# Edge-run staging in the preparation stage: three DRAM run tables merged into one interleaved table, with one indirect gather per group and a relocated SBUF landing area

A Trainium2 kernel in raw Bass, reviewed for correctness before it was run.

## The reference

~~~python
import numpy as np
import jax
import jax.numpy as jnp
def _softmax(x, axis=-1):
    return jax.nn.softmax(x, axis=axis)
def _gelu(x):
    return jax.nn.gelu(x, approximate=True)
def _silu(x):
    return jax.nn.silu(x)
def _sigmoid(x):
    return jax.nn.sigmoid(x)
def _layernorm(x, axis=-1, eps=1e-05):
    m = jnp.mean(x, axis=axis, keepdims=True)
    v = jnp.var(x, axis=axis, keepdims=True)
    return (x - m) / jnp.sqrt(v + eps)
def _scatter_add(tgt, idx, src, axis=0):
    return tgt.at[idx].add(src)
def _segment_sum(src, seg, n):
    return jax.ops.segment_sum(src, seg, n)
kernel_name = 'mk_gnn_resnorm_d4_gnn_r16_121b8e'
def setup_inputs(seed: int=0):
    np.random.seed(seed)
    _w = jnp.asarray
    def _rec_inputs():
        import jax
        import jax.numpy as jnp
        _gk = jax.random.key(seed)
        x = -0.000202 + 1 * jax.random.normal(jax.random.fold_in(_gk, 1), (6250, 128), jnp.float32)
        src = jax.random.randint(jax.random.fold_in(_gk, 2), (100000,), 0, 6250, jnp.int32)
        dst = jax.random.randint(jax.random.fold_in(_gk, 3), (100000,), 0, 6250, jnp.int32)
        _o = jnp.argsort(dst, stable=True)
        src = src[_o]
        dst = dst[_o]
        edge_weight = jax.random.uniform(jax.random.fold_in(_gk, 12), (100000,), jnp.float32, 0.0, 0.999999)
        return (x, src, dst, edge_weight)
    x, src, dst, edge_weight = _rec_inputs()
    def _L0_gnn_setup():
        import jax, jax.numpy as jnp
        import numpy as np
        NEG_SLOPE = 0.2
        EPS = 1e-16
        key = jax.random.key(seed)
        ks = jax.random.split(key, 6)
        N, F, H, C, E = (3125, 128, 8, 16, 37500)
        node_features = jax.random.normal(ks[0], (N, F), dtype=jnp.float32)
        edge_index = jax.random.randint(ks[1], (2, E), 0, N, dtype=jnp.int64)
        W = jax.random.normal(ks[2], (F, H * C), dtype=jnp.float32) * (1.0 / np.sqrt(F))
        att_src = jax.random.normal(ks[3], (H, C), dtype=jnp.float32)
        att_dst = jax.random.normal(ks[4], (H, C), dtype=jnp.float32)
        bias = jnp.zeros((H * C,), dtype=jnp.float32)
        return {'node_features': node_features, 'edge_index': edge_index, 'W': W, 'att_src': att_src, 'att_dst': att_dst, 'bias': bias}
    _L0_gnn_all = _L0_gnn_setup()
    _L0_gnn_in = {k: v for k, v in _L0_gnn_all.items() if k in ('W', 'att_src', 'att_dst', 'bias')}
    del _L0_gnn_all
    def _L1_gnn_setup():
        import jax, jax.numpy as jnp
        import numpy as np
        N = 6250
        E = 40000
        IN, HID, OUT = (128, 256, 128)
        def _glorot(key, shape):
            fan_in, fan_out = (shape[0], shape[1])
            lim = (6.0 / (fan_in + fan_out)) ** 0.5
            return jax.random.uniform(key, shape, jnp.float32, -lim, lim)
        key = jax.random.key(seed)
        ks = jax.random.split(key, 8)
        x = jax.random.normal(ks[0], (N, IN), jnp.float32)
        edge_index = jax.random.randint(ks[1], (2, E), 0, N, jnp.int64)
        w0a = _glorot(ks[2], (IN, HID))
        b0a = jnp.zeros((HID,), jnp.float32)
        w0b = _glorot(ks[3], (HID, HID))
        b0b = jnp.zeros((HID,), jnp.float32)
        w1a = _glorot(ks[4], (HID, HID))
        b1a = jnp.zeros((HID,), jnp.float32)
        w1b = _glorot(ks[5], (HID, HID))
        b1b = jnp.zeros((HID,), jnp.float32)
        w2a = _glorot(ks[6], (HID, OUT))
        b2a = jnp.zeros((OUT,), jnp.float32)
        w2b = _glorot(ks[7], (OUT, OUT))
        b2b = jnp.zeros((OUT,), jnp.float32)
        return dict(x=x, edge_index=edge_index, w0a=w0a, b0a=b0a, w0b=w0b, b0b=b0b, w1a=w1a, b1a=b1a, w1b=w1b, b1b=b1b, w2a=w2a, b2a=b2a, w2b=w2b, b2b=b2b)
    _L1_gnn_all = _L1_gnn_setup()
    _L1_gnn_in = {k: v for k, v in _L1_gnn_all.items() if k in ('w0a', 'b0a', 'w0b', 'b0b', 'w1a', 'b1a', 'w1b', 'b1b', 'w2a', 'b2a', 'w2b', 'b2b')}
    del _L1_gnn_all
    def _L2_gnn_setup():
        import jax, jax.numpy as jnp
        import numpy as np
        N = 6250
        E = 100000
        D_IN = 128
        D_OUT = 128
        HEADS = 4
        C = D_OUT // HEADS
        NEG_SLOPE = 0.2
        EPS_SOFTMAX = 1e-16
        EPS_LN = 1e-05
        def _gat_edge_conv(x, src, dst, W, att_src, att_dst, gat_bias, skip_W, skip_b, ln_g, ln_b):
            n = x.shape[0]
            h = (x @ W).reshape(n, HEADS, C)
            a_s = jnp.einsum('nhc,hc->nh', h, att_src)
            a_d = jnp.einsum('nhc,hc->nh', h, att_dst)
            e = jax.nn.leaky_relu(a_s[src] + a_d[dst], NEG_SLOPE)
            m = jax.ops.segment_max(e, dst, num_segments=n)
            p = jnp.exp(e - m[dst])
            z = jax.ops.segment_sum(p, dst, num_segments=n)
            alpha = p / (z[dst] + EPS_SOFTMAX)
            msg = h[src] * alpha[:, :, None]
            out = jax.ops.segment_sum(msg, dst, num_segments=n)
            out = out.reshape(n, HEADS * C) + gat_bias
            out = out + x @ skip_W + skip_b
            mu = out.mean(-1, keepdims=True)
            var = ((out - mu) ** 2).mean(-1, keepdims=True)
            return (out - mu) * jax.lax.rsqrt(var + EPS_LN) * ln_g + ln_b
        key = jax.random.key(seed)
        ks = jax.random.split(key, 10)
        x = jax.random.normal(ks[0], (N, D_IN), dtype=jnp.float32)
        edge_index = jax.random.randint(ks[1], (2, E), 0, N, dtype=jnp.int64)
        s = 1.0 / np.sqrt(D_IN)
        W = jax.random.normal(ks[2], (D_IN, HEADS * C), dtype=jnp.float32) * s
        att_src = jax.random.normal(ks[3], (HEADS, C), dtype=jnp.float32) * (1.0 / np.sqrt(C))
        att_dst = jax.random.normal(ks[4], (HEADS, C), dtype=jnp.float32) * (1.0 / np.sqrt(C))
        gat_bias = jax.random.normal(ks[5], (D_OUT,), dtype=jnp.float32) * 0.02
        skip_W = jax.random.normal(ks[6], (D_IN, D_OUT), dtype=jnp.float32) * s
        skip_b = jax.random.normal(ks[7], (D_OUT,), dtype=jnp.float32) * 0.02
        ln_g = jnp.ones((D_OUT,), dtype=jnp.float32)
        ln_b = jnp.zeros((D_OUT,), dtype=jnp.float32)
        return {'x': x, 'edge_index': edge_index, 'W': W, 'att_src': att_src, 'att_dst': att_dst, 'gat_bias': gat_bias, 'skip_W': skip_W, 'skip_b': skip_b, 'ln_g': ln_g, 'ln_b': ln_b}
    _L2_gnn_all = _L2_gnn_setup()
    _L2_gnn_in = {k: v for k, v in _L2_gnn_all.items() if k in ('W', 'att_src', 'att_dst', 'gat_bias', 'skip_W', 'skip_b', 'ln_g', 'ln_b')}
    del _L2_gnn_all
    def _L3_gnn_setup():
        import jax, jax.numpy as jnp
        import numpy as np
        N_NODES = 6250
        N_EDGES = 100000
        C_IN = 128
        C_HID = 128
        C_OUT = 128
        def _gcn_conv(x, row, col, ew, W, b, n_nodes):
            xw = x @ W
            deg = jax.ops.segment_sum(ew, col, num_segments=n_nodes)
            dinv = jnp.where(deg > 0, jax.lax.rsqrt(deg), 0.0)
            norm = dinv[row] * ew * dinv[col]
            msg = xw[row] * norm[:, None]
            out = jax.ops.segment_sum(msg, col, num_segments=n_nodes)
            return out + b
        key = jax.random.key(seed)
        ks = jax.random.split(key, 10)
        x = jax.random.normal(ks[0], (N_NODES, C_IN), dtype=jnp.float32)
        edge_index = jax.random.randint(ks[1], (2, N_EDGES), 0, N_NODES, dtype=jnp.int32)
        edge_weight = jax.random.uniform(ks[2], (N_EDGES,), dtype=jnp.float32)
        s = 1.0 / np.sqrt(C_HID)
        W1 = jax.random.uniform(ks[3], (C_IN, C_HID), minval=-s, maxval=s, dtype=jnp.float32)
        b1 = jnp.zeros((C_HID,), dtype=jnp.float32)
        W2 = jax.random.uniform(ks[4], (C_HID, C_HID), minval=-s, maxval=s, dtype=jnp.float32)
        b2 = jnp.zeros((C_HID,), dtype=jnp.float32)
        W3 = jax.random.uniform(ks[5], (C_HID, C_OUT), minval=-s, maxval=s, dtype=jnp.float32)
        b3 = jnp.zeros((C_OUT,), dtype=jnp.float32)
        return {'x': x, 'edge_index': edge_index, 'edge_weight': edge_weight, 'W1': W1, 'b1': b1, 'W2': W2, 'b2': b2, 'W3': W3, 'b3': b3}
    _L3_gnn_all = _L3_gnn_setup()
    _L3_gnn_in = {k: v for k, v in _L3_gnn_all.items() if k in ('W1', 'b1', 'W2', 'b2', 'W3', 'b3')}
    del _L3_gnn_all
    return {'x': x, 'src': src, 'dst': dst, 'edge_weight': edge_weight, 'L0_gnn_W': _L0_gnn_in['W'], 'L0_gnn_att_src': _L0_gnn_in['att_src'], 'L0_gnn_att_dst': _L0_gnn_in['att_dst'], 'L0_gnn_bias': _L0_gnn_in['bias'], 'L1_gnn_w0a': _L1_gnn_in['w0a'], 'L1_gnn_b0a': _L1_gnn_in['b0a'], 'L1_gnn_w0b': _L1_gnn_in['w0b'], 'L1_gnn_b0b': _L1_gnn_in['b0b'], 'L1_gnn_w1a': _L1_gnn_in['w1a'], 'L1_gnn_b1a': _L1_gnn_in['b1a'], 'L1_gnn_w1b': _L1_gnn_in['w1b'], 'L1_gnn_b1b': _L1_gnn_in['b1b'], 'L1_gnn_w2a': _L1_gnn_in['w2a'], 'L1_gnn_b2a': _L1_gnn_in['b2a'], 'L1_gnn_w2b': _L1_gnn_in['w2b'], 'L1_gnn_b2b': _L1_gnn_in['b2b'], 'L2_gnn_W': _L2_gnn_in['W'], 'L2_gnn_att_src': _L2_gnn_in['att_src'], 'L2_gnn_att_dst': _L2_gnn_in['att_dst'], 'L2_gnn_gat_bias': _L2_gnn_in['gat_bias'], 'L2_gnn_skip_W': _L2_gnn_in['skip_W'], 'L2_gnn_skip_b': _L2_gnn_in['skip_b'], 'L2_gnn_ln_g': _L2_gnn_in['ln_g'], 'L2_gnn_ln_b': _L2_gnn_in['ln_b'], 'L3_gnn_W1': _L3_gnn_in['W1'], 'L3_gnn_b1': _L3_gnn_in['b1'], 'L3_gnn_W2': _L3_gnn_in['W2'], 'L3_gnn_b2': _L3_gnn_in['b2'], 'L3_gnn_W3': _L3_gnn_in['W3'], 'L3_gnn_b3': _L3_gnn_in['b3']}
def reference(x, src, dst, edge_weight, L0_gnn_W, L0_gnn_att_src, L0_gnn_att_dst, L0_gnn_bias, L1_gnn_w0a, L1_gnn_b0a, L1_gnn_w0b, L1_gnn_b0b, L1_gnn_w1a, L1_gnn_b1a, L1_gnn_w1b, L1_gnn_b1b, L1_gnn_w2a, L1_gnn_b2a, L1_gnn_w2b, L1_gnn_b2b, L2_gnn_W, L2_gnn_att_src, L2_gnn_att_dst, L2_gnn_gat_bias, L2_gnn_skip_W, L2_gnn_skip_b, L2_gnn_ln_g, L2_gnn_ln_b, L3_gnn_W1, L3_gnn_b1, L3_gnn_W2, L3_gnn_b2, L3_gnn_W3, L3_gnn_b3):
    import jax
    import jax.numpy as jnp
    def _L0_gnn_ref(node_features, edge_index, W, att_src, att_dst, bias):
        import jax, jax.numpy as jnp
        import numpy as np
        NEG_SLOPE = 0.2
        EPS = 1e-16
        N = node_features.shape[0]
        H, C = att_src.shape
        x = (node_features @ W).reshape(N, H, C)
        loop = jnp.arange(N, dtype=edge_index.dtype)
        src = jnp.concatenate([edge_index[0], loop])
        dst = jnp.concatenate([edge_index[1], loop])
        a_src = jnp.einsum('nhc,hc->nh', x, att_src)
        a_dst = jnp.einsum('nhc,hc->nh', x, att_dst)
        alpha = jax.nn.leaky_relu(a_src[src] + a_dst[dst], NEG_SLOPE)
        amax = jax.ops.segment_max(alpha, dst, num_segments=N)
        alpha = jnp.exp(alpha - amax[dst])
        asum = jax.ops.segment_sum(alpha, dst, num_segments=N)
        alpha = alpha / (asum[dst] + EPS)
        msgs = x[src] * alpha[:, :, None]
        out = jax.ops.segment_sum(msgs, dst, num_segments=N)
        out = out.reshape(N, H * C) + bias
        return jax.nn.selu(out)
    def _L1_gnn_ref(x, edge_index, w0a, b0a, w0b, b0b, w1a, b1a, w1b, b1b, w2a, b2a, w2b, b2b):
        import jax, jax.numpy as jnp
        import numpy as np
        N = 6250
        E = 40000
        IN, HID, OUT = (128, 256, 128)
        def _glorot(key, shape):
            fan_in, fan_out = (shape[0], shape[1])
            lim = (6.0 / (fan_in + fan_out)) ** 0.5
            return jax.random.uniform(key, shape, jnp.float32, -lim, lim)
        src, dst = (edge_index[0], edge_index[1])
        n = x.shape[0]
        layers = [(w0a, b0a, w0b, b0b), (w1a, b1a, w1b, b1b), (w2a, b2a, w2b, b2b)]
        for wa, ba, wb, bb in layers:
            agg = jax.ops.segment_sum(x[src], dst, num_segments=n)
            h = x + agg
            h = jnp.maximum(h @ wa + ba, 0.0) @ wb + bb
            x = jnp.maximum(h, 0.0)
        return x
    def _L2_gnn_ref(x, edge_index, W, att_src, att_dst, gat_bias, skip_W, skip_b, ln_g, ln_b):
        import jax, jax.numpy as jnp
        import numpy as np
        N = 6250
        E = 100000
        D_IN = 128
        D_OUT = 128
        HEADS = 4
        C = D_OUT // HEADS
        NEG_SLOPE = 0.2
        EPS_SOFTMAX = 1e-16
        EPS_LN = 1e-05
        def _gat_edge_conv(x, src, dst, W, att_src, att_dst, gat_bias, skip_W, skip_b, ln_g, ln_b):
            n = x.shape[0]
            h = (x @ W).reshape(n, HEADS, C)
            a_s = jnp.einsum('nhc,hc->nh', h, att_src)
            a_d = jnp.einsum('nhc,hc->nh', h, att_dst)
            e = jax.nn.leaky_relu(a_s[src] + a_d[dst], NEG_SLOPE)
            m = jax.ops.segment_max(e, dst, num_segments=n)
            p = jnp.exp(e - m[dst])
            z = jax.ops.segment_sum(p, dst, num_segments=n)
            alpha = p / (z[dst] + EPS_SOFTMAX)
            msg = h[src] * alpha[:, :, None]
            out = jax.ops.segment_sum(msg, dst, num_segments=n)
            out = out.reshape(n, HEADS * C) + gat_bias
            out = out + x @ skip_W + skip_b
            mu = out.mean(-1, keepdims=True)
            var = ((out - mu) ** 2).mean(-1, keepdims=True)
            return (out - mu) * jax.lax.rsqrt(var + EPS_LN) * ln_g + ln_b
        n = x.shape[0]
        loops = jnp.arange(n, dtype=edge_index.dtype)
        src = jnp.concatenate([edge_index[0], loops])
        dst = jnp.concatenate([edge_index[1], loops])
        return _gat_edge_conv(x, src, dst, W, att_src, att_dst, gat_bias, skip_W, skip_b, ln_g, ln_b)
    def _L3_gnn_ref(x, edge_index, edge_weight, W1, b1, W2, b2, W3, b3):
        import jax, jax.numpy as jnp
        import numpy as np
        N_NODES = 6250
        N_EDGES = 100000
        C_IN = 128
        C_HID = 128
        C_OUT = 128
        def _gcn_conv(x, row, col, ew, W, b, n_nodes):
            xw = x @ W
            deg = jax.ops.segment_sum(ew, col, num_segments=n_nodes)
            dinv = jnp.where(deg > 0, jax.lax.rsqrt(deg), 0.0)
            norm = dinv[row] * ew * dinv[col]
            msg = xw[row] * norm[:, None]
            out = jax.ops.segment_sum(msg, col, num_segments=n_nodes)
            return out + b
        n = x.shape[0]
        loop = jnp.arange(n, dtype=edge_index.dtype)
        row = jnp.concatenate([edge_index[0], loop])
        col = jnp.concatenate([edge_index[1], loop])
        ew = jnp.concatenate([edge_weight, jnp.ones((n,), dtype=edge_weight.dtype)])
        h = _gcn_conv(x, row, col, ew, W1, b1, n)
        h = jax.nn.relu(h)
        h = _gcn_conv(h, row, col, ew, W2, b2, n)
        h = jax.nn.relu(h)
        h = _gcn_conv(h, row, col, ew, W3, b3, n)
        return h
    edge_index = jnp.stack([src, dst])
    x = _layernorm(x + _L0_gnn_ref(x, edge_index, L0_gnn_W, L0_gnn_att_src, L0_gnn_att_dst, L0_gnn_bias), axis=-1)
    x = _layernorm(x + _L1_gnn_ref(x, edge_index, L1_gnn_w0a, L1_gnn_b0a, L1_gnn_w0b, L1_gnn_b0b, L1_gnn_w1a, L1_gnn_b1a, L1_gnn_w1b, L1_gnn_b1b, L1_gnn_w2a, L1_gnn_b2a, L1_gnn_w2b, L1_gnn_b2b), axis=-1)
    x = _layernorm(x + _L2_gnn_ref(x, edge_index, L2_gnn_W, L2_gnn_att_src, L2_gnn_att_dst, L2_gnn_gat_bias, L2_gnn_skip_W, L2_gnn_skip_b, L2_gnn_ln_g, L2_gnn_ln_b), axis=-1)
    x = _layernorm(x + _L3_gnn_ref(x, edge_index, edge_weight, L3_gnn_W1, L3_gnn_b1, L3_gnn_W2, L3_gnn_b2, L3_gnn_W3, L3_gnn_b3), axis=-1)
    return x
_drawn_inputs = setup_inputs
def setup_inputs(seed=0):
    import zlib
    import numpy as np
    out = dict(_drawn_inputs(seed))
    spreads = {'L0_gnn_bias': (0.0, 0.1),
     'L1_gnn_b0a': (0.0, 0.597),
     'L1_gnn_b0b': (0.0, 0.376),
     'L1_gnn_b1a': (0.0, 2.0),
     'L1_gnn_b1b': (0.0, 2.0),
     'L1_gnn_b2a': (0.0, 2.0),
     'L1_gnn_b2b': (0.0, 2.0),
     'L2_gnn_ln_g': (1.0, 0.2),
     'L2_gnn_ln_b': (0.0, 0.1),
     'L3_gnn_b1': (0.0, 0.39),
     'L3_gnn_b2': (0.0, 0.1),
     'L3_gnn_b3': (0.0, 0.1)}
    factors = {'edge_weight': 61.948,
     'L0_gnn_att_dst': 22.664,
     'L2_gnn_att_src': 64.0,
     'L2_gnn_att_dst': 64.0,
     'L2_gnn_gat_bias': 4.778,
     'L2_gnn_skip_b': 5.594}
    for name, (base, spread) in spreads.items():
        noise = np.random.default_rng([zlib.crc32(name.encode()), seed]).standard_normal(out[name].shape)
        drawn = base * np.exp(spread * noise) if base else spread * noise
        out[name] = jnp.asarray(drawn.astype(out[name].dtype))
    for name, factor in factors.items():
        out[name] = (out[name] * factor).astype(out[name].dtype)
    return out
~~~

## The kernel before

This version passed the check below.

Parts that the change does not touch are left out, as marked.

~~~python
from contextlib import ExitStack
import concourse.bass as bass
from concourse import mybir
fp32 = mybir.dt.float32
bf16 = mybir.dt.bfloat16
i32 = mybir.dt.int32
ALU = mybir.AluOpType
ACT = mybir.ActivationFunctionType
AX = mybir.AxisListType
DVE_ONLY = [mybir.EngineType.DVE]
PE_ONLY = [mybir.EngineType.PE]
P = 128
N = 6250
D = 128
E = 100000
TILES = -(-N // P)
NPAD = TILES * P
RUNS = -(-E // P)
EPAD = RUNS * P
U = 16
QUAD = 4
QUADS = 13
GROUP = QUAD * QUADS
GROUPS = -(-(RUNS + TILES - 1) // GROUP)
STEPS = GROUPS * GROUP
TURNS = STEPS // U
BATCH = 7
BATCHES = TILES // BATCH
HID = 256
ACCW = HID + 1
BIG = 2.0 ** 100
LN_EPS = 1e-5
SOFTMAX_EPS = 1e-16
SLOPE = 0.2
SELU_SCALE = 1.0507009873554805
SELU_ALPHA = 1.6732632423543772
COUNT_ROWS = 125
COUNT_COLS = E // COUNT_ROWS
MOST = 20
SUM_ROW = 16
WIDE = D + 8
assert GROUPS % 2 == 0 and TILES % BATCH == 0 and COUNT_ROWS * COUNT_COLS == E and STEPS % U == 0
class Signal:
    def __init__(self, nc, name):
        self.sem = nc.alloc_semaphore(name)
# ... lines 46 to 48 left out
    def past(self, n):
        self.base += n
class Parts:
    def __init__(self, room):
        self.room, self.end = room, 0
    def take(self, a, b, c=1):
        begin, self.end = self.end, self.end + a * b * c
        part = self.room[:, begin:self.end]
        if c == 1:
            return part.rearrange("p (a b) -> p a b", a=a)
        return part.rearrange("p (a b c) -> p a b c", a=a, b=b)
class Memory:
    def __init__(self, nc, ctx):
        def sb(name, shape, dt=fp32):
            return ctx.enter_context(nc.sbuf_tensor(name, shape, dt))
        self.nc = nc
        self.rows = {w: nc.dram_tensor(f"rows_{w}", (NPAD, w), fp32, kind="Internal").ap()
                     for w in (128, 132, 136, 256)}
        self.run_dst = nc.dram_tensor("run_dst", (RUNS, P), i32, kind="Internal").ap()
        self.run_src = nc.dram_tensor("run_src", (RUNS, P), i32, kind="Internal").ap()
        self.run_weight = nc.dram_tensor("run_weight", (RUNS, P), fp32, kind="Internal").ap()
        self.tile_list = nc.dram_tensor("tile_list", (1, STEPS), i32, kind="Internal").ap()
        self.x = sb("x", [P, TILES, D])
        acc = sb("acc", [P, (TILES + 1) * ACCW])
        self.acc_flat = acc[:, :]
        self.acc = acc[:, :].rearrange("p (t c) -> p t c", c=ACCW)
        parts = Parts(acc)
        self.sums = parts.take(TILES + 1, WIDE)
        self.new_top = parts.take(TILES + 1, 8)
        self.turned = parts.take(1, QUAD * P).bitcast(bf16).rearrange("p a (b c) -> p (a b) c", b=2)
        self.message = parts.take(2, QUAD, WIDE)
        self.arrived = parts.take(GROUP, 8)
        self.rest = parts.take(8, GROUP)
        self.lastone = parts.take(3 * QUAD // 2, P).bitcast(bf16).rearrange("p a (b c) -> p (a b) c", b=2)
        self.self_p = parts.take(TILES, 8)
        self.nodes = parts.take(2, QUAD, 16)
        self.group_local = parts.take(1, GROUP)[:, 0]
        self.group_last = parts.take(1, GROUP)[:, 0]
        self.scans = parts.take(8, P)[0:GROUP]
        room = sb("room", [P, 2 * GROUP * WIDE])
        self.wide = room[:, :].rearrange("p (b s w) -> p b s w", b=2, w=WIDE)
        parts = Parts(room)
        self.tmp = parts.take(TILES, D)
        self.stage = parts.take(BATCH, HID)
        stageT = parts.take(2, BATCH * P)
        self.gathered = parts.take(U, HID)
        self.stageT = (stageT, self.gathered[:, 0:BATCH, :].rearrange("p a b -> p (a b)").rearrange("p (k n) -> p k n", k=2))
        self.shift = sb("shift", [P, TILES + 1, 16])
        self.top = sb("top", [P, TILES + 1, 8])
        self.self_a = sb("self_a", [P, TILES, 8])
        self.small = sb("small", [P, TILES + 1, 8])
        self.mean = sb("mean", [P, TILES])
        self.var = sb("var", [P, TILES])
        self.dinv = sb("dinv", [P, TILES])
        self.local = sb("local", [P, STEPS])
        self.last = sb("last", [P, STEPS])
        self.src = sb("src", [P, STEPS], i32)
        self.weight = sb("weight", [P, STEPS])
        self.tile_of = sb("tile_of", [1, STEPS], i32)
        self.reset = sb("reset", [GROUP, GROUPS + 1, P])
        self.identity = sb("identity", [P, P])
        self.columns = sb("columns", [P, P])
        self.ones = sb("ones", [P, P])
        self.pick = sb("pick", [P, 2, U // 2], i32)
        self.onehot = sb("onehot", [P, 5 * QUAD, P])
        self.columns_b = sb("columns_b", [P, P], bf16)
# ... lines 115 to 123 left out
        self.psum = ctx.enter_context(nc.psum_tensor("psum", [P, 8, 512], fp32))
# ... lines 125 to 128 left out
        self.s_chain = signal("s_chain")
        self.s_loaded = signal("s_loaded")
        self.s_stored = signal("s_stored")
        self.s_const_ready = signal("s_const_ready")
# ... lines 133 to 166 left out
        self.s_gate = signal("s_gate")
        self.s_rows = [Signal(nc, f"s_rows_{u}") for u in range(U)]
class Chain:
    def __init__(self, engine, done, turn=None, per_turn=0):
# ... lines 171 to 177 left out
    def wait(self):
        before = self.done.at(self.n)
        if self.turn is not None:
            before = self.turn * self.per_turn + before
        self.engine.wait_ge(self.done.sem, before)
def start_stage(m):
    with m.nc.Block() as block:
        @block.sync
        def _(sp):
            for raised in m.signals:
                if raised is not m.s_loaded and raised is not m.s_stored:
                    sp.sem_inc(raised.sem, 1)
                    raised.past(1)
def gate(m, engine):
    engine.sem_inc(m.s_gate.sem, 1)
def spread(vector, *shape):
    return vector.partition_broadcast(P)
def over_tiles(ap, width, tiles=TILES):
    return ap.unsqueeze(2).broadcast_to([P, tiles, width])
def over_nodes(row, width, tiles=TILES):
    return row.unsqueeze(1).broadcast_to([P, tiles, width])
def by_head(ap, heads):
    return ap.rearrange("p t (h c) -> p t h c", h=heads)
def load_stage(m, w, params, x):
    nc = m.nc
    count_dst = m.gathered[0:COUNT_ROWS, 0:4, 0:HID].rearrange("p a b -> p (a b)")[:, 0:COUNT_COLS].bitcast(i32)
    pad = EPAD - E
    with nc.Block() as block:
        @block.sync
        def _(sp):
            n = 0
            full = (TILES - 1) * P
            sp.wait_ge(m.s_const_ready.sem, m.s_const_ready.at(2))
            sp.dma_start(m.x[:, 0:TILES - 1, :], x[0:full, :].rearrange("(t p) d -> p t d", p=P)).then_inc(m.s_loaded.sem, 16)
            sp.dma_start(m.x[0:N - full, TILES - 1, :], x[full:N, :]).then_inc(m.s_loaded.sem, 16)
            sp.dma_start(count_dst, w["dst"].rearrange("(p c) -> p c", c=COUNT_COLS)).then_inc(m.s_loaded.sem, 16)
            n += 3
            whole = RUNS - 1
            for runs, name in ((m.run_dst, "dst"), (m.run_src, "src"), (m.run_weight, "edge_weight")):
                sp.dma_start(runs[0:whole, :], w[name][0:whole * P].rearrange("(r e) -> r e", e=P)).then_inc(m.s_loaded.sem, 16)
                sp.dma_start(runs[whole:RUNS, 0:P - pad], w[name][whole * P:E].rearrange("(r e) -> r e", r=1)).then_inc(m.s_loaded.sem, 16)
                n += 2
            for runs, row in ((m.run_dst, 0), (m.run_src, 1), (m.run_weight, 1)):
                source = m.pick_pad[0:1, row, 0:pad]
                if runs is m.run_weight:
                    source = source.bitcast(fp32)
                sp.dma_start(runs[whole:RUNS, P - pad:P], source).then_inc(m.s_loaded.sem, 16)
                n += 1
            for tile, source in params:
                sp.dma_start(tile, source).then_inc(m.s_loaded.sem, 16)
                n += 1
            sp.wait_ge(m.s_loaded.sem, m.s_loaded.at(16 * n))
            m.s_loaded.past(16 * n)
        @block.vector
        def _(dve):
            nc.vector.memset(m.pick_pad[0:1, 0, :], -1)
            nc.vector.memset(m.pick_pad[0:1, 1, :], 0).then_inc(m.s_const_ready.sem, 1)
            nc.vector.memset(m.ones[:, :], 1.0)
            nc.vector.memset(m.x[:, TILES - 1, :], 0.0).then_inc(m.s_const_ready.sem, 1)
        @block.gpsimd
        def _(pool):
            nc.gpsimd.memset(m.identity[:, :], 0.0).then_inc(m.s_copied.sem, 1)
            pool.wait_ge(m.s_copied.sem, m.s_copied.at(1))
            nc.gpsimd.affine_select(out=m.identity[:, :], in_=m.identity[:, :], compare_op=ALU.not_equal, fill=1.0,
                                    base=0, pattern=[[-1, P]], channel_multiplier=1)
            nc.gpsimd.iota(m.columns_i[:, :], pattern=[[1, P]], base=0, channel_multiplier=0)
            nc.gpsimd.iota(m.step_number_i[:, :], pattern=[[GROUP, GROUPS]], base=0, channel_multiplier=1)
    m.s_const_ready.past(2)
    m.s_copied.past(1)
    return count_dst
def prepare_stage(m, count_dst):
    nc = m.nc
    T1 = TILES + 1
    dstf = m.tmp[0:COUNT_ROWS, 0:7, :].rearrange("p a b -> p (a b)")[:, 0:COUNT_COLS]
    junk = [m.tmp[0:COUNT_ROWS, t:t + 7, :].rearrange("p a b -> p (a b)")[:, 0:COUNT_COLS] for t in (7, 14)]
    at = iter(range(21, TILES))
    def scratch(width, dt=fp32):
        s = m.tmp[:, next(at), 0:width]
        return s if dt is fp32 else s.bitcast(dt)
    bounds, below = scratch(T1), scratch(T1)
    start, start_i, first = scratch(T1), scratch(T1, i32), scratch(TILES)
    end_i, final, filled, length = scratch(TILES, i32), scratch(TILES), scratch(TILES), scratch(TILES)
    upto, lead, number = scratch(TILES), scratch(TILES), scratch(TILES)
    step = m.step_number
    tile = scratch(GROUPS)[0:GROUP, :]
    tile_i = scratch(GROUPS, i32)[0:GROUP, :]
    run = scratch(GROUPS)[0:GROUP, :]
    run_i = scratch(GROUPS, i32)[0:GROUP, :]
    tile128 = scratch(GROUPS)[0:GROUP, :]
    match = m.match
    row_i = {name: rows.rearrange("p (g e) -> p g e", g=GROUPS) for name, rows in m.row_i.items()}
    row_f = m.prep_float
    GT = [GROUP, GROUPS, TILES]
    GP = [GROUP, GROUPS, P]
    with nc.Block() as block:
        @block.vector
        def _(dve):
            c = Chain(dve, m.s_chain)
            c.link(nc.vector.tensor_copy(m.columns[:, :], m.columns_i[:, :]))
            c.link(nc.vector.tensor_copy(m.columns_b[:, :], m.columns_i[:, :]))
            c.link(nc.vector.tensor_copy(m.step_number[:, :], m.step_number_i[:, :]))
            c.link(nc.vector.tensor_copy(dstf, count_dst))
            c.link(nc.vector.tensor_scalar(bounds, m.columns[:, 0:T1], float(P), None, ALU.mult))
            c.link(nc.vector.tensor_copy(number, m.columns[:, 0:TILES]))
            c.link(nc.vector.memset(below, 0.0))
            dve.sem_inc(m.s_dve_turn.sem, 1)
            with dve.Fori(0, T1 // 2) as pair:
                for b in range(2):
                    dve.wait_ge(m.s_dve_turn.sem, pair * 2 + m.s_dve_turn.at(b))
                    nc.vector.tensor_scalar(junk[b], dstf, bounds[0:COUNT_ROWS, bass.ds(pair * 2 + b, 1)], 0.0, ALU.is_lt, ALU.add,
                                            accum_out=below[0:COUNT_ROWS, bass.ds(pair * 2 + b, 1)]).then_inc(m.s_dve_turn.sem, 1)
            dve.wait_ge(m.s_dve_turn.sem, m.s_dve_turn.at(T1 + 1))
            nc.vector.tensor_copy(number, m.columns[:, 0:TILES]).then_inc(m.s_copied.sem, 1)
# ... lines 291 to 302 left out
            c.link(nc.vector.tensor_tensor(length, length, filled, ALU.mult))
            c.link(nc.vector.memset(lead, 0.0))
            c.link(nc.vector.tensor_tensor_scan(upto, length, lead, 0.0, ALU.add, ALU.add))
            c.link(nc.vector.tensor_tensor(lead, length, upto, ALU.subtract))
            c.link(nc.vector.tensor_tensor(lead, lead, first, ALU.add))
            steps3 = step[0:GROUP, :].unsqueeze(2).broadcast_to(GT)
            c.link(nc.vector.tensor_tensor(match, upto[0:GROUP, :].unsqueeze(1).broadcast_to(GT), steps3, ALU.is_le))
            c.link(nc.vector.tensor_reduce(tile, match, AX.X, ALU.add))
            c.link(nc.vector.tensor_tensor(match, number[0:GROUP, :].unsqueeze(1).broadcast_to(GT),
                                           tile.unsqueeze(2).broadcast_to(GT), ALU.is_equal))
            c.link(nc.vector.tensor_tensor(match, match, lead[0:GROUP, :].unsqueeze(1).broadcast_to(GT), ALU.mult))
            c.link(nc.vector.tensor_reduce(run, match, AX.X, ALU.add))
            c.link(nc.vector.tensor_tensor(run, run, step[0:GROUP, :], ALU.add))
            c.link(nc.vector.tensor_scalar(run, run, float(RUNS - 1), None, ALU.min))
            c.link(nc.vector.tensor_copy(run_i, run))
            c.link(nc.vector.tensor_copy(tile_i, tile))
            nc.vector.tensor_scalar(tile128, tile, float(P), None, ALU.mult).then_inc(m.s_indices_ready.sem, 1)
            for u in range(U):
                dve.wait_ge(m.s_rows[u].sem, m.s_rows[u].at(16 * len(range(3 * GROUPS)[u::U])))
            c.link(nc.vector.tensor_copy(row_f[:, 0], row_i["dst"]))
            c.link(nc.vector.tensor_copy(row_f[:, 1], row_i["src"]))
            c.link(nc.vector.tensor_copy(row_f[:, 2], row_i["weight"].bitcast(fp32)))
            c.link(nc.vector.memset(m.reset[:, GROUPS, :], 0.0))
            c.link(nc.vector.memset(m.reset[:, 0:GROUPS, 0:1], 0.0))
            c.link(nc.vector.tensor_tensor(m.reset[:, 0:GROUPS, 1:P], row_f[:, 0, :, 1:P], row_f[:, 0, :, 0:P - 1], ALU.is_equal))
            c.link(nc.vector.memset(row_f[:, 3], 1.0))
            c.link(nc.vector.tensor_scalar(row_f[:, 3, :, 0:P - 1], m.reset[:, 0:GROUPS, 1:P], -1.0, 1.0, ALU.mult, ALU.add))
            c.link(nc.vector.tensor_scalar(m.reset[:, 0:GROUPS, :], m.reset[:, 0:GROUPS, :], -1.0, BIG, ALU.add, ALU.mult))
            c.link(nc.vector.tensor_tensor(row_f[:, 0], row_f[:, 0], tile128.unsqueeze(2).broadcast_to(GP), ALU.subtract))
            c.link(nc.vector.tensor_scalar(row_f[:, 4], row_f[:, 0], float(2 * NPAD), None, ALU.add))
            c.link(nc.vector.tensor_tensor(row_f[:, 3], row_f[:, 3], row_f[:, 4], ALU.mult))
            nc.vector.tensor_scalar(row_f[:, 3], row_f[:, 3], float(-2 * NPAD), None, ALU.add).then_inc(m.s_copied.sem, 1)
            for a, target in enumerate((m.local, m.src, m.weight, m.last)):
                dve.wait_ge(m.s_turned_up.sem, m.s_turned_up.at(a + 1))
                nc.vector.tensor_copy(target[:, :].rearrange("p (a b) -> p a b", a=2),
                                      m.psum[:, 2 * a:2 * a + 2, 0:STEPS // 2]).then_inc(m.s_evacuated.sem, 1)
            nc.vector.memset(m.acc[:, :, :], 0.0)
            m.s_chain.past(c.n)
        @block.tensor
        def _(pe):
            pe.wait_ge(m.s_copied.sem, m.s_copied.at(1))
            nc.tensor.matmul(m.psum[:, 0, 0:T1], m.ones[:, :], below[:, :], start=True, stop=True).then_inc(m.s_multiplied.sem, 1)
            pe.wait_ge(m.s_copied.sem, m.s_copied.at(2))
            for a in range(4):
                for g in range(GROUPS):
                    at = g % (GROUPS // 2) * GROUP
                    turned = nc.tensor.transpose(m.psum[:, 2 * a + g // (GROUPS // 2), at:at + GROUP], row_f[:, a, g, :],
                                                 m.identity[0:GROUP, 0:GROUP])
                turned.then_inc(m.s_turned_up.sem, 1)
        @block.gpsimd
        def _(pool):
            pool.wait_ge(m.s_indices_ready.sem, m.s_indices_ready.at(1))
            for g in range(GROUPS):
                for a, (name, runs) in enumerate((("dst", m.run_dst), ("src", m.run_src), ("weight", m.run_weight_i))):
                    nc.gpsimd.indirect_dma_start(
                        row_i[name][:, g, :], None, runs, bass.IndirectOffsetOnAxis(ap=run_i[:, g:g + 1], axis=0)
                    ).then_inc(m.s_rows[(3 * g + a) % U].sem, 16)
        @block.sync
        def _(sp):
            sp.wait_ge(m.s_indices_ready.sem, m.s_indices_ready.at(1))
            with nc.allow_non_contiguous_dma("a small table"):
                sp.dma_start(m.tile_list.rearrange("o (g p) -> (o p) g", p=GROUP), tile_i,
                             allow_slow_non_contiguous=True).then_inc(m.s_stored.sem, 16)
            sp.wait_ge(m.s_stored.sem, m.s_stored.at(16))
            sp.dma_start(m.tile_of[:, :], m.tile_list).then_inc(m.s_loaded.sem, 16)
            sp.wait_ge(m.s_loaded.sem, m.s_loaded.at(16))
    m.s_dve_turn.past(1 + T1)
    m.s_copied.past(2)
    m.s_multiplied.past(1)
    m.s_indices_ready.past(1)
    for u in range(U):
        m.s_rows[u].past(16 * len(range(3 * GROUPS)[u::U]))
    m.s_turned_up.past(4)
    m.s_evacuated.past(4)
    m.s_stored.past(16)
    m.s_loaded.past(16)
def dense_stage(m, source, blocks, weight, width, target, bias=None, relu=False, scale=False, table=None):
    nc = m.nc
    turned = m.psum[:, 0:4, :].rearrange("p b c -> p (b c)")
    product = m.psum[:, 4:8, :].rearrange("p b c -> p (b c)")
    final = m.s_evacuated if not relu else m.s_final
    def batches(engine, step):
        with engine.Fori(0, BATCHES // 2) as pair:
            for half in range(2):
                step(pair * 2 + half, half)
        step(BATCHES - 1, (BATCHES - 1) % 2)
    assert BATCHES % 2 == 1
    with nc.Block() as block:
        @block.scalar
        def _(act):
            def stage(b):
                act.wait_ge(m.s_turned_up.sem, b + m.s_turned_up.at(0))
                gate(m, act)
                nc.scalar.copy(m.stage[:, :, 0:blocks * P], source[:, bass.ds(b * BATCH, BATCH), 0:blocks * P]).then_inc(m.s_copied.sem, 1)
            def unload(b, half):
                act.wait_ge(m.s_turned_up.sem, b + m.s_turned_up.at(1))
# ... lines 399 to 407 left out
        def _(dve):
            def take(b, half):
                dve.wait_ge(m.s_multiplied.sem, b + m.s_multiplied.at(1))
                out = target[:, bass.ds(b * BATCH, BATCH), 0:width]
                got = product[:, 0:BATCH * width].rearrange("p (t n) -> p t n", n=width)
                if scale:
                    nc.vector.tensor_tensor(out, got, over_tiles(m.dinv[:, bass.ds(b * BATCH, BATCH)], width, BATCH), ALU.mult).then_inc(m.s_evacuated.sem, 1)
                elif bias is None:
                    nc.vector.tensor_scalar(out, got, 1.0, None, ALU.mult).then_inc(m.s_evacuated.sem, 1)
                else:
# ... lines 418 to 423 left out
        def _(pe):
# ... lines 425 to 432 left out
            def multiply(b, half):
                pe.wait_ge(m.s_turned_copied.sem, b + m.s_turned_copied.at(1))
                pe.wait_ge(m.s_evacuated.sem, b + m.s_evacuated.at(0))
                for t in range(BATCH):
                    for k in range(blocks):
                        mm = nc.tensor.matmul(product[:, t * width:(t + 1) * width], m.stageT[half][:, k, t * P:(t + 1) * P],
                                              weight[:, k, 0:width], start=(k == 0), stop=(k == blocks - 1))
                mm.then_inc(m.s_multiplied.sem, 1)
            turn(0)
# ... lines 442 to 446 left out
        if table is not None:
            @block.sync
            def _(sp):
                rows = table.rearrange("(t p) d -> p t d", p=P)
                for b in range(BATCHES):
                    sp.wait_ge(final.sem, final.at(b + 1))
                    sp.dma_start(rows[:, b * BATCH:(b + 1) * BATCH, :], target[:, b * BATCH:(b + 1) * BATCH, 0:width]).then_inc(m.s_stored.sem, 16)
                sp.wait_ge(m.s_stored.sem, m.s_stored.at(16 * BATCHES))
    for s in (m.s_copied, m.s_turned_up, m.s_turned_copied, m.s_multiplied, m.s_evacuated):
# ... lines 456 to 460 left out
def store_stage(m, stores):
    nc = m.nc
    with nc.Block() as block:
        @block.sync
        def _(sp):
            for target, source in stores:
                sp.dma_start(target.rearrange("(t p) d -> p t d", p=P), source).then_inc(m.s_stored.sem, 16)
            sp.wait_ge(m.s_stored.sem, m.s_stored.at(16 * len(stores)))
    m.s_stored.past(16 * len(stores))
def pool_gathers(m, pool, table, width):
    nc = m.nc
    half = U // 2
    with pool.Fori(0, TURNS) as i:
        for u in range(U):
# ... lines 475 to 478 left out
            nc.gpsimd.indirect_dma_start(
                m.gathered[:, u, 0:width], None, table,
                bass.IndirectOffsetOnAxis(ap=m.pick[:, u // half, u % half:u % half + 1], axis=0)
            ).then_inc(m.s_rows[u].sem, 16)
def load_tiles(m, start, count=U, engines=DVE_ONLY):
    _, tiles = m.nc.values_load_multi_w_load_instructions(
        m.tile_of[0:1, bass.ds(start, count)], engines=engines, min_val=0, max_val=TILES,
        skip_runtime_bounds_check_because="prepare_stage counts the tiles that end before a step: 0 to TILES")
    return tiles
def tile_row(ap, tile, width):
    return ap[:, bass.ds(tile, 1), 0:width].rearrange("p o c -> p (o c)")
def sum_stage(m, table, width, weighted=False, degree=False):
    nc = m.nc
    S, L = 4, 3
    total = width + degree
    with nc.Block() as block:
# ... lines 495 to 498 left out
        def _(dve):
            dve.sem_inc(m.s_added.sem, S)
            with dve.Fori(0, TURNS) as i:
                tiles = load_tiles(m, i * U)
                for j in range(U + L):
                    if j < U:
                        dve.wait_ge(m.s_summed.sem, i * U + m.s_summed.at(U + j - S + 1))
                        one = (m.local[:, bass.ds(i * U + j, 1)], ALU.is_equal)
                        if weighted:
                            nc.vector.tensor_scalar(m.onehot[:, j % S, :], m.columns[:, :], one[0],
                                                    m.weight[:, bass.ds(i * U + j, 1)], one[1], ALU.mult).then_inc(m.s_onehot_ready.sem, 1)
                        else:
                            nc.vector.tensor_scalar(m.onehot[:, j % S, :], m.columns[:, :], one[0], None, one[1]).then_inc(m.s_onehot_ready.sem, 1)
                    if j >= L:
# ... lines 513 to 515 left out
                        row = tile_row(m.acc, tiles[k], total)
                        nc.vector.tensor_tensor(row, row, m.psum[:, k % S, 0:total], ALU.add).then_inc(m.s_added.sem, 1)
        @block.scalar
        def _(act):
            half = U // 2
            with act.Fori(0, TURNS) as i:
                for h in range(2):
                    for v in range(h * half, (h + 1) * half):
                        act.wait_ge(m.s_rows[v].sem, i * 16 + m.s_rows[v].at(0))
                    gate(m, act)
                    nc.scalar.copy(m.pick[:, h, :], m.src[:, bass.ds(i * U + h * half, half)]).then_inc(m.s_picked.sem, 1)
                    if not degree:
                        continue
                    for u in range(h * half, (h + 1) * half):
                        act.wait_ge(m.s_summed.sem, i * U + m.s_summed.at(u + 1))
                        nc.scalar.copy(m.gathered[:, u, width:width + 1], m.weight[:, bass.ds(i * U + u, 1)]).then_inc(m.s_degree_put.sem, 1)
        @block.tensor
        def _(pe):
            pe.sem_inc(m.s_summed.sem, U)
            with pe.Fori(0, TURNS) as i:
                for u in range(U):
                    pe.wait_ge(m.s_onehot_ready.sem, i * U + m.s_onehot_ready.at(u + 1))
                    pe.wait_ge(m.s_rows[u].sem, i * 16 + m.s_rows[u].at(16))
                    if degree:
                        pe.wait_ge(m.s_degree_put.sem, i * U + m.s_degree_put.at(u + 1))
# ... lines 541 to 551 left out
def attention_stage(m, table, heads):
    nc = m.nc
    H = heads
    W = D + H
    C = D // H
    SLOTS = 5
    LAST_SLOTS = 3
    ROWS = U // 2
    LOGITS, MESSAGE, ADD = 2, 3, 5
    TAKE = 2
    LINKS = 6 + 3 * QUADS
# ... lines 563 to 573 left out
    with nc.Block() as block:
        @block.gpsimd
        def _(pool):
            with pool.Fori(0, GROUPS // 2) as pair:
                for b in range(2):
                    g = pair * 2 + b
                    pool.wait_ge(m.s_group_free.sem, at(m.s_group_free, g, 1, 1))
                    gate(m, pool)
                    nc.gpsimd.tensor_copy(m.pick_group[:, b, :], m.src[:, bass.ds(g * GROUP, GROUP)]).then_inc(m.s_picked.sem, 1)
                    pool.wait_ge(m.s_picked.sem, at(m.s_picked, g, 1, 1))
                    gate(m, pool)
                    for v in range(GROUP):
                        nc.gpsimd.indirect_dma_start(
                            m.wide[:, b, v, 0:W], None, table,
                            bass.IndirectOffsetOnAxis(ap=m.pick_group[:, b, v:v + 1], axis=0)).then_inc(m.s_rows[b * ROWS + v % ROWS].sem, 16)
        @block.sync
        def _(sp):
# ... lines 591 to 633 left out
        def _(dve):
# ... lines 635 to 647 left out
            with dve.Fori(0, GROUPS // 2) as pair, dve.Fori(0, 2) as b:
# ... lines 649 to 657 left out
                for j in range(QUADS + TAKE):
# ... lines 659 to 663 left out
                    for u in range(QUAD):
                        if q >= 0:
                            row = tile_row(m.top, tiles[(q * QUAD + u) % MOST], H)
                            dve.wait_ge(m.s_top.sem, at(m.s_top, g, GROUP, 2 * QUAD + q * QUAD + u))
                            nc.vector.tensor_tensor(row, columns(q % 2, H)[:, u, :], row, ALU.max).then_inc(m.s_top.sem, 1)
                        if j < QUADS:
                            one = nc.vector.tensor_scalar(m.lastone[:, j % LAST_SLOTS * QUAD + u, :], m.columns_b[:, :],
# ... lines 671 to 693 left out
                for j in range(QUADS + ADD):
# ... lines 695 to 702 left out
                    for u in range(QUAD):
                        if add >= 0:
# ... lines 705 to 707 left out
                            row = tile_row(m.sums, tiles[k % MOST], W)
                            nc.vector.tensor_tensor(row, row, m.psum[:, u, 0:W], ALU.add).then_inc(m.s_added.sem, 1)
                        h = (j - QUADS - LOGITS) * QUAD + u
                        if 0 <= h < H:
# ... lines 712 to 819 left out
def head_stage(m, att_src, att_dst, heads, wide):
    nc = m.nc
    H = heads
# ... lines 823 to 859 left out
def loop_stage(m, heads, wide):
    nc = m.nc
    H = heads
# ... lines 863 to 865 left out
    with nc.Block() as block:
        @block.sync
        def _(sp):
            sp.dma_start(h, wide.rearrange("(t p) d -> p t d", p=P)[:, :, 0:D]).then_inc(m.s_loaded.sem, 16)
            sp.wait_ge(m.s_loaded.sem, m.s_loaded.at(16))
        @block.vector
        def _(dve):
# ... lines 873 to 876 left out
            dve.wait_ge(m.s_act_turn.sem, m.s_act_turn.at(1))
            dve.wait_ge(m.s_loaded.sem, m.s_loaded.at(16))
            c.link(nc.vector.tensor_tensor(m.sums[:, 0:TILES, D:D + H], m.sums[:, 0:TILES, D:D + H], p, ALU.add))
            c.link(nc.vector.tensor_tensor(by_head(h, H), by_head(h, H), p.unsqueeze(3).broadcast_to([P, TILES, H, D // H]), ALU.mult))
# ... lines 881 to 889 left out
def divide_heads(m, c, heads, bias):
    nc = m.nc
    H = heads
# ... lines 893 to 1016 left out
def scale_stage(m, bias=None, relu=False):
    nc = m.nc
    out = m.acc[:, 0:TILES, 0:D]
    with nc.Block() as block:
        @block.vector
        def _(dve):
            c = Chain(dve, m.s_chain)
            c.link(nc.vector.tensor_tensor(out, out, over_tiles(m.dinv[:, :], D), ALU.mult))
            if bias is not None:
                c.link(nc.vector.tensor_tensor(out, out, over_nodes(bias, D), ALU.add))
            if relu:
                c.link(nc.vector.tensor_scalar(out, out, 0.0, None, ALU.max))
            m.n = c.n
    m.s_chain.past(m.n)
def output_stage(m, out):
    nc = m.nc
    full = (TILES - 1) * P
    with nc.Block() as block:
        @block.sync
        def _(sp):
            sp.dma_start(out[0:full, :].rearrange("(t p) d -> p t d", p=P), m.x[:, 0:TILES - 1, :]).then_inc(m.s_stored.sem, 16)
            sp.dma_start(out[full:N, :], m.x[0:N - full, TILES - 1, :]).then_inc(m.s_stored.sem, 16)
            sp.wait_ge(m.s_stored.sem, m.s_stored.at(32))
    m.s_stored.past(32)
def build(nc, w, out):
    with ExitStack() as ctx:
        m = Memory(nc, ctx)
        def sb(name, shape, dt=fp32):
            return ctx.enter_context(nc.sbuf_tensor(name, shape, dt))
        m.run_weight_i = m.run_weight.bitcast(i32)
        m.pick_pad = sb("pick_pad", [1, 2, P], i32)
        m.columns_i = sb("columns_i", [P, P], i32)
        m.step_number_i = sb("step_number_i", [P, GROUPS], i32)
        m.step_number = sb("step_number", [P, GROUPS])
        m.pick_group = sb("pick_group", [P, 2, GROUP], i32)
        flat = m.acc_flat
        size = GROUPS * P
        m.prep_float = flat[0:GROUP, 0:5 * size].rearrange("p (a g e) -> p a g e", a=5, g=GROUPS)
        loaned = m.gathered[0:GROUP].rearrange("p a b -> p (a b)")
        m.row_i = {"dst": loaned[:, 0:size].bitcast(i32), "src": loaned[:, size:2 * size].bitcast(i32),
                   "weight": flat[0:GROUP, 5 * size:6 * size].bitcast(i32)}
        m.match = m.stage[0:GROUP].rearrange("p a b -> p (a b)")[:, 0:GROUPS * TILES].rearrange("p (g t) -> p g t", g=GROUPS)
        params = []
        def weight(name, inputs, width):
            blocks = inputs // P
            t = sb("w_" + name, [P, blocks, width])
            params.append((t[:, :, :], w[name].rearrange("(k p) n -> p k n", p=P)))
            return t
        def row(name, width=D):
            t = sb("r_" + name, [P, width])
            source = w[name]
            if len(source.shape) == 2:
                source = source.rearrange("h c -> (h c)")
            params.append((t[:, :], spread(source)))
            return t[:, :]
        g0, g1, g2, g3 = "L0_gnn_", "L1_gnn_", "L2_gnn_", "L3_gnn_"
        W0 = weight(g0 + "W", D, D)
        s0, d0, b0 = row(g0 + "att_src"), row(g0 + "att_dst"), row(g0 + "bias")
        w0a, w0b = weight(g1 + "w0a", D, HID), weight(g1 + "w0b", HID, HID)
        w1a, w1b = weight(g1 + "w1a", HID, HID), weight(g1 + "w1b", HID, HID)
        w2a, w2b = weight(g1 + "w2a", HID, D), weight(g1 + "w2b", D, D)
        b0a, b0b = row(g1 + "b0a", HID), row(g1 + "b0b", HID)
        b1a, b1b = row(g1 + "b1a", HID), row(g1 + "b1b", HID)
        b2a, b2b = row(g1 + "b2a"), row(g1 + "b2b")
        W2, skip = weight(g2 + "W", D, D), weight(g2 + "skip_W", D, D)
        s2, d2 = row(g2 + "att_src"), row(g2 + "att_dst")
        gb, sbias, lng, lnb = row(g2 + "gat_bias"), row(g2 + "skip_b"), row(g2 + "ln_g"), row(g2 + "ln_b")
        G = [weight(g3 + f"W{n}", D, D) for n in (1, 2, 3)]
        gbias = [row(g3 + f"b{n}") for n in (1, 2, 3)]
        start_stage(m)
        count_dst = load_stage(m, w, params, w["x"])
        prepare_stage(m, count_dst)
        dense_stage(m, m.x, 1, W0, D, m.acc)
        head_stage(m, s0, d0, 8, m.rows[136])
        attention_stage(m, m.rows[136], 8)
        loop_stage(m, 8, m.rows[136])
        selu_stage(m, b0)
        store_stage(m, [(m.rows[128], m.acc[:, 0:TILES, 0:D])])
        sum_stage(m, m.rows[128], D, degree=True)
        degree_stage(m)
        dense_stage(m, m.acc, 1, w0a, HID, m.acc, b0a, relu=True)
        dense_stage(m, m.acc, 2, w0b, HID, m.acc, b0b, relu=True, table=m.rows[256])
        sum_stage(m, m.rows[256], HID)
        dense_stage(m, m.acc, 2, w1a, HID, m.acc, b1a, relu=True)
        dense_stage(m, m.acc, 2, w1b, HID, m.acc, b1b, relu=True)
        dense_stage(m, m.acc, 2, w2a, D, m.acc, table=m.rows[128])
        sum_stage(m, m.rows[128], D)
        bias_relu_stage(m, b2a)
        dense_stage(m, m.acc, 1, w2b, D, m.acc, b2b, relu=True)
        residual_stage(m, m.acc)
        dense_stage(m, m.x, 1, W2, D, m.acc)
        head_stage(m, s2, d2, 4, m.rows[132])
        attention_stage(m, m.rows[132], 4)
        loop_stage(m, 4, m.rows[132])
        divide_stage(m, gb)
        dense_stage(m, m.x, 1, skip, D, m.tmp)
        skip_norm_stage(m, sbias, lng, lnb)
        residual_stage(m, m.sums)
        for n in range(3):
            dense_stage(m, m.x if n == 0 else m.acc, 1, G[n], D, m.acc, scale=True, table=m.rows[128])
            sum_stage(m, m.rows[128], D, weighted=True)
            scale_stage(m, gbias[n], relu=n < 2)
        residual_stage(m, m.acc)
        output_stage(m, out)
def kernel(**inputs):
# ... lines 1122 to 1126 left out
    for name, value in inputs.items():
        a = _np.ascontiguousarray(value)
        arrays[f"in_{name}"] = a
        w[name] = nc.dram_tensor(f"in_{name}", a.shape, mybir.dt.from_np(a.dtype), kind="ExternalInput").ap()
    nc.disable_value_cache = True
    out = nc.dram_tensor("out_x", (N, D), fp32, kind="ExternalOutput").ap()
# ... lines 1133 to 1135 left out
~~~

## The change

Destination, source and weight of each 128-edge run now sit side by side in one DRAM row of 3 × 128 words, `runs`. `prepare_stage` therefore fetches a run with one indirect DMA of 384 words instead of three of 128, so it issues 16 gathers instead of 48. Weights travel as int32 bit patterns and are viewed as fp32 again when they are copied into `prep_float`. The landing buffer `prep_rows` takes the last 3 × 2048 columns of `room`, which the preparation scratch does not use.

~~~diff
--- before.py
+++ after.py
@@ -63,11 +63,9 @@
             return ctx.enter_context(nc.sbuf_tensor(name, shape, dt))
         self.nc = nc
         self.rows = {w: nc.dram_tensor(f"rows_{w}", (NPAD, w), fp32, kind="Internal").ap()
                      for w in (128, 132, 136, 256)}
-        self.run_dst = nc.dram_tensor("run_dst", (RUNS, P), i32, kind="Internal").ap()
-        self.run_src = nc.dram_tensor("run_src", (RUNS, P), i32, kind="Internal").ap()
-        self.run_weight = nc.dram_tensor("run_weight", (RUNS, P), fp32, kind="Internal").ap()
+        self.runs = nc.dram_tensor("runs", (RUNS, 3 * P), i32, kind="Internal").ap()
         self.tile_list = nc.dram_tensor("tile_list", (1, STEPS), i32, kind="Internal").ap()
         self.x = sb("x", [P, TILES, D])
         acc = sb("acc", [P, (TILES + 1) * ACCW])
         self.acc_flat = acc[:, :]
@@ -85,8 +83,9 @@
         self.group_local = parts.take(1, GROUP)[:, 0]
         self.group_last = parts.take(1, GROUP)[:, 0]
         self.scans = parts.take(8, P)[0:GROUP]
         room = sb("room", [P, 2 * GROUP * WIDE])
+        self.room_flat = room[:, :]
         self.wide = room[:, :].rearrange("p (b s w) -> p b s w", b=2, w=WIDE)
         parts = Parts(room)
         self.tmp = parts.take(TILES, D)
         self.stage = parts.take(BATCH, HID)
@@ -212,17 +211,15 @@
             sp.dma_start(m.x[0:N - full, TILES - 1, :], x[full:N, :]).then_inc(m.s_loaded.sem, 16)
             sp.dma_start(count_dst, w["dst"].rearrange("(p c) -> p c", c=COUNT_COLS)).then_inc(m.s_loaded.sem, 16)
             n += 3
             whole = RUNS - 1
-            for runs, name in ((m.run_dst, "dst"), (m.run_src, "src"), (m.run_weight, "edge_weight")):
-                sp.dma_start(runs[0:whole, :], w[name][0:whole * P].rearrange("(r e) -> r e", e=P)).then_inc(m.s_loaded.sem, 16)
-                sp.dma_start(runs[whole:RUNS, 0:P - pad], w[name][whole * P:E].rearrange("(r e) -> r e", r=1)).then_inc(m.s_loaded.sem, 16)
+            for a, edges in enumerate((w["dst"], w["src"], w["edge_weight"].bitcast(i32))):
+                runs = m.runs[:, a * P:(a + 1) * P]
+                sp.dma_start(runs[0:whole, :], edges[0:whole * P].rearrange("(r e) -> r e", e=P)).then_inc(m.s_loaded.sem, 16)
+                sp.dma_start(runs[whole:RUNS, 0:P - pad], edges[whole * P:E].rearrange("(r e) -> r e", r=1)).then_inc(m.s_loaded.sem, 16)
                 n += 2
-            for runs, row in ((m.run_dst, 0), (m.run_src, 1), (m.run_weight, 1)):
-                source = m.pick_pad[0:1, row, 0:pad]
-                if runs is m.run_weight:
-                    source = source.bitcast(fp32)
-                sp.dma_start(runs[whole:RUNS, P - pad:P], source).then_inc(m.s_loaded.sem, 16)
+            for a, row in enumerate((0, 1, 1)):
+                sp.dma_start(m.runs[whole:RUNS, (a + 1) * P - pad:(a + 1) * P], m.pick_pad[0:1, row, 0:pad]).then_inc(m.s_loaded.sem, 16)
                 n += 1
             for tile, source in params:
                 sp.dma_start(tile, source).then_inc(m.s_loaded.sem, 16)
                 n += 1
@@ -264,9 +261,9 @@
     run = scratch(GROUPS)[0:GROUP, :]
     run_i = scratch(GROUPS, i32)[0:GROUP, :]
     tile128 = scratch(GROUPS)[0:GROUP, :]
     match = m.match
-    row_i = {name: rows.rearrange("p (g e) -> p g e", g=GROUPS) for name, rows in m.row_i.items()}
+    rows = m.prep_rows
     row_f = m.prep_float
     GT = [GROUP, GROUPS, TILES]
     GP = [GROUP, GROUPS, P]
     with nc.Block() as block:
@@ -317,12 +314,12 @@
             c.link(nc.vector.tensor_copy(run_i, run))
             c.link(nc.vector.tensor_copy(tile_i, tile))
             nc.vector.tensor_scalar(tile128, tile, float(P), None, ALU.mult).then_inc(m.s_indices_ready.sem, 1)
             for u in range(U):
-                dve.wait_ge(m.s_rows[u].sem, m.s_rows[u].at(16 * len(range(3 * GROUPS)[u::U])))
-            c.link(nc.vector.tensor_copy(row_f[:, 0], row_i["dst"]))
-            c.link(nc.vector.tensor_copy(row_f[:, 1], row_i["src"]))
-            c.link(nc.vector.tensor_copy(row_f[:, 2], row_i["weight"].bitcast(fp32)))
+                dve.wait_ge(m.s_rows[u].sem, m.s_rows[u].at(16 * len(range(GROUPS)[u::U])))
+            c.link(nc.vector.tensor_copy(row_f[:, 0], rows[:, :, 0]))
+            c.link(nc.vector.tensor_copy(row_f[:, 1], rows[:, :, 1]))
+            c.link(nc.vector.tensor_copy(row_f[:, 2], rows[:, :, 2].bitcast(fp32)))
             c.link(nc.vector.memset(m.reset[:, GROUPS, :], 0.0))
             c.link(nc.vector.memset(m.reset[:, 0:GROUPS, 0:1], 0.0))
             c.link(nc.vector.tensor_tensor(m.reset[:, 0:GROUPS, 1:P], row_f[:, 0, :, 1:P], row_f[:, 0, :, 0:P - 1], ALU.is_equal))
             c.link(nc.vector.memset(row_f[:, 3], 1.0))
@@ -352,12 +349,11 @@
         @block.gpsimd
         def _(pool):
             pool.wait_ge(m.s_indices_ready.sem, m.s_indices_ready.at(1))
             for g in range(GROUPS):
-                for a, (name, runs) in enumerate((("dst", m.run_dst), ("src", m.run_src), ("weight", m.run_weight_i))):
-                    nc.gpsimd.indirect_dma_start(
-                        row_i[name][:, g, :], None, runs, bass.IndirectOffsetOnAxis(ap=run_i[:, g:g + 1], axis=0)
-                    ).then_inc(m.s_rows[(3 * g + a) % U].sem, 16)
+                nc.gpsimd.indirect_dma_start(
+                    rows[:, g].rearrange("p a e -> p (a e)"), None, m.runs, bass.IndirectOffsetOnAxis(ap=run_i[:, g:g + 1], axis=0)
+                ).then_inc(m.s_rows[g % U].sem, 16)
         @block.sync
         def _(sp):
             sp.wait_ge(m.s_indices_ready.sem, m.s_indices_ready.at(1))
             with nc.allow_non_contiguous_dma("a small table"):
@@ -370,9 +366,9 @@
     m.s_copied.past(2)
     m.s_multiplied.past(1)
     m.s_indices_ready.past(1)
     for u in range(U):
-        m.s_rows[u].past(16 * len(range(3 * GROUPS)[u::U]))
+        m.s_rows[u].past(16 * len(range(GROUPS)[u::U]))
     m.s_turned_up.past(4)
     m.s_evacuated.past(4)
     m.s_stored.past(16)
     m.s_loaded.past(16)
@@ -1042,20 +1038,19 @@
     with ExitStack() as ctx:
         m = Memory(nc, ctx)
         def sb(name, shape, dt=fp32):
             return ctx.enter_context(nc.sbuf_tensor(name, shape, dt))
-        m.run_weight_i = m.run_weight.bitcast(i32)
         m.pick_pad = sb("pick_pad", [1, 2, P], i32)
         m.columns_i = sb("columns_i", [P, P], i32)
         m.step_number_i = sb("step_number_i", [P, GROUPS], i32)
         m.step_number = sb("step_number", [P, GROUPS])
         m.pick_group = sb("pick_group", [P, 2, GROUP], i32)
         flat = m.acc_flat
         size = GROUPS * P
         m.prep_float = flat[0:GROUP, 0:5 * size].rearrange("p (a g e) -> p a g e", a=5, g=GROUPS)
-        loaned = m.gathered[0:GROUP].rearrange("p a b -> p (a b)")
-        m.row_i = {"dst": loaned[:, 0:size].bitcast(i32), "src": loaned[:, size:2 * size].bitcast(i32),
-                   "weight": flat[0:GROUP, 5 * size:6 * size].bitcast(i32)}
+        room = m.room_flat
+        m.prep_rows = room[0:GROUP, 2 * GROUP * WIDE - 3 * size:2 * GROUP * WIDE].bitcast(i32).rearrange("p (g a e) -> p g a e", g=GROUPS, a=3)
+        assert TILES * D + GROUPS * TILES <= 2 * GROUP * WIDE - 3 * size
         m.match = m.stage[0:GROUP].rearrange("p a b -> p (a b)")[:, 0:GROUPS * TILES].rearrange("p (g t) -> p g t", g=GROUPS)
         params = []
         def weight(name, inputs, width):
             blocks = inputs // P
~~~

## The check

The check is the build for the chip, then a run in the instruction-level simulator with its race detector on. The run must end, and the outputs must be finite and agree with the reference within bounds. The ways it can end:

A. it passes
B. a data race: two accesses to the same memory (SBUF, PSUM or DRAM) that nothing orders, a PSUM bank conflict among them
C. a semaphore race: a wait that different increments can meet, or an increment or clear that is not ordered with a wait and can change what the wait sees
D. deadlock or hang: instructions wait on each other for ever, whether the build finds the cycle, the simulator stops, or the run times out
E. NaN or inf turns up in an output or on the way
F. wrong values: finite, but they differ from the reference by more than the check allows
G. a read of memory that was never written or still holds another tile's data, or an access out of bounds
H. the build refuses the kernel: no space, an operand or instruction that the hardware rules do not allow, or a check of the builder such as low-precision accumulation
I. the chip stops the program with an error

## The review, before the run

Constants: TILES = 49, RUNS = 782, pad = 96, GROUP = 52, GROUPS = 16, U = 16, STEPS = 832, size = 2048. `room` has 2·52·136 = 14144 columns.

**SBUF overlap of `prep_rows` (largest risk).** It occupies room columns 8000 to 14144 on partitions 0–51.
- `tmp` is 0–6272, `stage` 6272–8064, `stageT` 8064–9856 and `gathered` 9856–13952.
- In `prepare_stage`, `match` takes the first 784 columns of `stage`, so it ends at 7056. The new assert checks 7056 <= 8000.
- The visible scratch rows use `tmp` indices 21 to 37, and `junk` uses 7 to 20. All stay below 6272.
- The 64 columns shared with the tail of `stage` are untouched in this stage, and so is `stageT`.
- `count_dst` (9856–10656) does lie under the landing area. Its only reader shown is `c.link(nc.vector.tensor_copy(dstf, count_dst))`. That copy is chained well before the `tile128` instruction that raises `s_indices_ready`, and pool waits on `s_indices_ready` before any gather. The old `loaned` buffer overlapped `count_dst` with the same ordering.
- The next users of the area, `dense_stage` and later, run in later Blocks, after DVE has waited for every gather and read the rows.

**Semaphore counts.**
- Gather g increments `s_rows[g % U]` by 16. With 16 groups, each semaphore gets exactly one gather.
- The wait is `at(16 * len(range(GROUPS)[u::U]))`, which is at(16), and `past` advances by the same 16.
- No two gathers in flight share a semaphore, so no partial count can satisfy a wait. Later stages shown are relative to `base` and follow.
- `s_loaded`: 3 + 6 + 3 + params DMAs, the same n as before, with one wait for the total.
- The `s_chain` link count is unchanged: three copies replace three copies.

**DRAM table coverage.**
- For each a, `runs[0:whole, :]` writes rows 0–780, columns 128a to 128a+128.
- The tail writes row 781, columns 128a to 128a+32. Edges 99968 to 100000 are 32 values.
- The pad writes columns (a+1)·128−96 = 128a+32 up to (a+1)·128.
- Together these cover all 782 × 384 words once, with no overlap. The nine writes are unordered among themselves but byte-disjoint. The gather reads follow the `s_loaded` wait and the end of the load Block.
- The three large writes now interleave in 512-byte runs at a 1536-byte pitch. A detector that compared only bounding ranges would see overlap here, while one that compares bytes would not.

**Gather shape.**
- `rows[:, g]` is [52, 3, 128]; steps 128 and 1 merge to a contiguous [52, 384].
- The source `m.runs` is the whole (782, 384) tensor, so the axis-0 index scales by 384.
- `run` is still clamped to RUNS − 1.

**Layout and dtypes.**
- `"p (g a e) -> p g a e"` matches the column order dst, src, weight. `rows[:, :, 0]` is [52, 16, 128] with group step 384, which matches `row_f[:, 0]`.
- dst and src are int32 copied to fp32, and are exact at these magnitudes.
- The weight is bitcast to int32 on the DRAM input and back to fp32 on read. Both DMAs see int32 on both sides, so there is no cast on the sync queue.
- Pad weight bits 0 are 0.0, and pad dst is −1 as before.
- All bitcasts keep a 4-byte size. Similar bitcasts on sliced and indexed views were already present.

**DMA rules.** The innermost dimension of every new DMA is contiguous. `loop_stage` already reads a DRAM row slice `[:, :, 0:D]` on sync without the non-contiguous permission.

**Uninitialised reads.** All 52 × 16 × 384 landing words are written before the DVE copies. The acc columns 5·size to 6·size are no longer used in preparation, and `memset(m.acc[:, :, :], 0.0)` still initialises the whole buffer.

**Removed names.** `run_dst`, `run_weight_i` and `row_i` have no remaining use in the code shown.

**Least trusted place:** the interleaved DRAM writes to `m.runs` from three DMAs in flight together, followed by the one-dimensional `w["edge_weight"].bitcast(i32)`.

Chances: A 89%, B 4%, C 1%, D 1%, E 0.5%, F 1.5%, G 1%, H 2%, I 0%.

Forecast: A

## The result

The version passed the check.

## Why

The version passed. Four places carried the risk.

**The landing area.** `room` has 2·52·136 = 14144 columns, and `prep_rows` takes the last 3·2048 = 6144, from 8000 on. `tmp` ends at 6272. `match` takes 16·49 = 784 columns from there and ends at 7056, which is what `assert TILES * D + GROUPS * TILES <= 2 * GROUP * WIDE - 3 * size` states. The area overlaps the last 64 columns of `stage`, all of `stageT` and all of `gathered`, but the preparation code shown uses only `count_dst` there.

`count_dst` covers columns 9856 to 10656, where groups 4 to 6 land. Its shown reader is `c.link(nc.vector.tensor_copy(dstf, count_dst))`. After that copy the counting works on `dstf` in `tmp`. Pool starts with `pool.wait_ge(m.s_indices_ready.sem, m.s_indices_ready.at(1))`, and the `tile128` instruction that raises this signal stands far later in the DVE chain. The earlier version, which passed, had its `dst` rows over the same columns behind the same wait. A landing area moved down by 945 columns would have reached into `match`. The assert would stop the build if that move came from the constants it names; it does not read the slice itself, so a change to the slice alone would get past it.

**The semaphores.** Three lines have to agree: the increment on `m.s_rows[g % U]`, DVE's wait for `16 * len(range(GROUPS)[u::U])`, and the `past` after the Block. With 16 groups and U = 16 each semaphore gets one gather, so each of the three is 16. A wait left at `3 * GROUPS` would have asked for 48 and never been met. A `past` left there would have put the base 32 too high, and later waits on `s_rows` would have asked for increments that do not come.

**The column order.** The loads put destination, source and weight at `a * P` within a row. The gather writes `rows[:, g].rearrange("p a e -> p (a e)")`, 384 adjacent words, and the view is `"p (g a e) -> p g a e"`. Reads through `rows[:, :, 0]`, `1` and `2` pick the same fields. With the view laid out as `(a g e)` instead, the three fields of a group would have lain 2048 words apart, and `(a e)` would not have been one contiguous run. With the fields loaded in another order than the reads pick them, the values would have been wrong.

**The bits of the weights.** `w["edge_weight"].bitcast(i32)` makes both sides of the sync-queue load int32, and `rows[:, :, 2].bitcast(fp32)` restores the type before the copy. Without the first bitcast the DMA would be a cast, which the Trainium skill's page "DMA: Bandwidth & Descriptors" allows only from the GpSimd queue. Without the second, the bit patterns would have been converted as integers.

The table is fully written: rows 0 to 780 in three column blocks, and in row 781 the 32 real words and 96 pad words of each block. The writes share no byte, and the waits on `s_loaded` and the end of the load Block precede the gathers.

The evidence does not attribute the pass to any one of these points, since no variant with a part undone was run. The effect of 16 gathers in place of 48 on time is not run either.

## On a chip

A chip run is not shown. The skill page on DMA says that transfers below 512 B make the engine read, modify and write; the code writes row 781 of `m.runs` in neighbouring pieces of 128 B and 384 B from DMAs that nothing orders among themselves. The old tables had the same pairing, and neither the page nor the run says whether such a write can disturb the neighbouring bytes.

## The review in hindsight

The forecast was right. The deciding step was laying out `room` in columns: the review set `prep_rows` at 8000 to 14144 against `match` ending at 7056, then noticed that `count_dst` lies underneath. It closed that overlap by naming the reader and the `s_indices_ready` wait, and by recalling that the old `loaned` buffer overlapped `count_dst` behind the same ordering. The count of one gather per semaphore, checked against wait and `past`, closed the hang.

Its least trusted place, the interleaved writes to `m.runs`, caused no complaint. The review had already shown those writes to be byte-disjoint; its remark that a detector comparing only bounding ranges "would see overlap here" was conditional and left open which kind the tool is; all data races together stood at 4%.

One gap: it treated the small pieces of row 781 only as a matter of disjoint bytes and did not bring up the read-modify-write that the skill page describes for transfers under 512 B. That has no bearing on this check.

## What to carry to other kernels

When a buffer moves into a shared room, write down the column range of everything else in that room and, for each overlap, name the last reader and the wait that stands between it and the new writer. When several DMAs are merged into one, check the increment, the wait and the base advance as one set, with real numbers. When fields of different types share one table, follow each field from its load through the view to its read, and see that every DMA has the same dtype on both sides unless it is issued from GpSimd.
